# A change to a kernel

A Trainium2 kernel in raw Bass. Each change is traced through the code before it is run; then its result is given, and at the end why.

## The inputs

The reference program's inputs, by name, type and shape:

~~~text
L0_attn_x: float32 [2, 1024, 512]
L0_attn_w_q: float32 [512, 512]
L0_attn_w_k: float32 [512, 512]
L0_attn_w_v: float32 [512, 512]
L0_attn_w_o: float32 [512, 512]
L0_ffn_weight: float32 [512, 512]
L0_ffn_bias: float32 [512]
L0_ffn_ln_gamma: float32 [512]
L0_ffn_ln_beta: float32 [512]
~~~

## The kernel

This version passes the check below. Parts that the changes do not touch are left out, as marked.

~~~python
from contextlib import ExitStack
import concourse.bass as bass
from concourse import mybir
F32 = mybir.dt.float32
F16 = mybir.dt.float16
ALU = mybir.AluOpType
ACT = mybir.ActivationFunctionType
AX = mybir.AxisListType
BATCH, T, C, HEADS = 2, 1024, 512, 16
D = C // HEADS
P = 128
TILES = T // P
CC = C // P
HALF = 512
BLOCKS = T // HALF
GH = P // D
GROUPS = HEADS // GH
SETS = 3
LN_EPS = 1e-5
Q_EPS = 1e-5
W_SCALE = 64.0
QK_SCALE = 16.0
CTX_SCALE = 16.0
EXP_SCALE = float(D) ** -0.5 / (QK_SCALE * QK_SCALE)
MAX_SCALE = 2048.0
MASK_ROW = 3 * D
MAX_ROW = MASK_ROW + TILES
ROWS_A = MAX_ROW
ROWS_B = MAX_ROW + 2
STEPS = 48
ALL = BATCH * GROUPS
A_START, B_START = 6, 18
SUM_LAG, PV_LAG = 5, 7
P_PLACES = 4
A_ORDER = [(i, half) for i in range(TILES) for half in range(i // 4 + 1)]
A_UNITS = len(A_ORDER)
B_ORDER = [(half, j) for half in range(BLOCKS) for j in range(4 * half + 4)]
B_END = STEPS * (ALL + 1) + B_START + STEPS
LAST_STEP = B_END + PV_LAG + 6
O0_START = STEPS * ALL
O1_START = B_END - 20
CTX_STEPS = [B_START + STEPS * (g + 3) + 10 for g in range(GROUPS)]
def macaron(nc, x, w_q, w_k, w_v, w_o, w_f, bias, gamma, beta, cos_t, sin_t, ident_in, ident16_in,
            q_rows, k_rows, spread, out):
    ctx = ExitStack()
    with ctx:
        def sb(name, shape, dt):
            return ctx.enter_context(nc.sbuf_tensor(name, shape, dt))
        def sem(name):
            return ctx.enter_context(nc.semaphore(name))
        def each(name):
            return [sem(f"{name}{b}") for b in range(BATCH)]
        def dram(name, shape, dt):
            return nc.dram_tensor(name, shape, dt, kind="Internal").ap()
# ... lines 55 to 62 left out
        cos_s = sb("cos_s", [P, T], F32)
        sin_s = sb("sin_s", [P, T], F32)
        qst = sb("qst", [P, SETS, GH, T], F16)
        kst = sb("kst", [P, SETS, GH, T], F16)
        rhl = sb("rhl", [P, 2, 2, HALF], F16)
        t1 = sb("t1", [P, 2, HALF], F32)
# ... lines 69 to 72 left out
        ident16 = sb("ident16", [P, P], F16)
# ... lines 74 to 77 left out
        rot = sb("rot", [P, 2, HALF], F32)
# ... lines 79 to 84 left out
        rmax = sb("rmax", [P, HEADS * A_UNITS], F32)
        mparts = sb("mparts", [P, 2, 2, TILES], F16)
        mrows = sb("mrows", [2 * TILES, 2, P], F16)
        hold = sb("hold", [P, 12], F32)
        def flat(tile, n):
            part = tile[:, :, :] if n is None else tile[:, n, :, :]
            return part.rearrange("p h t -> p (h t)").bitcast(F32).rearrange("p (a b) -> p a b", a=4)
# ... lines 92 to 106 left out
        bank = [ctx.enter_context(nc.psum_tensor(f"bank{i}", [P, HALF], F32)) for i in range(8)]
        pa = bank[0:3]
# ... lines 109 to 111 left out
        pp = bank[7]
# ... lines 113 to 120 left out
        s_tables = sem("s_tables")
# ... lines 122 to 135 left out
        s_rstd = sem("s_rstd")
# ... lines 137 to 152 left out
        s_ffn3 = each("s_ffn3_")
        s_up3 = each("s_up3_")
        s_proj = sem("s_proj")
        s_rot = sem("s_rot")
        s_spread = [sem(f"s_spread{i}") for i in range(2)]
        s_rope = sem("s_rope")
        s_rh = sem("s_rh")
        s_rl = sem("s_rl")
        s_stack = [sem(f"s_stack{i}") for i in range(4)]
        s_qa = sem("s_qa")
        s_max = sem("s_max")
        s_mp = sem("s_mp")
        s_mtr = sem("s_mtr")
        s_mrows = sem("s_mrows")
# ... lines 167 to 175 left out
        s_cl = sem("s_cl")
        s_o = each("s_o")
        s_oup = each("s_oup")
# ... lines 179 to 185 left out
        block = ctx.enter_context(nc.Block())
        def proj_unit(k, lag=0):
            g, r = divmod(k - lag, STEPS)
            if 0 <= g < ALL and r % A_UNITS < 6:
                return g, r // A_UNITS, r % A_UNITS
        def proj_after(k, lag):
            u = proj_unit(k, lag)
            return u[:2] if u and u[2] == 5 else None
        def v_unit(k, lag=0):
            n, i = divmod(k - lag, 6)
            if 0 <= n < BATCH * TILES:
                return n // TILES, n % TILES, i
        def o_unit(k, lag=0):
            r, i = divmod(k - lag - O0_START, 12)
            if 0 <= r < TILES and i < 6:
                return 0, r, i
        def o_late(k, lag=0):
            r, i = divmod(k - lag - O1_START, 6)
            if 0 <= r < 4:
                return 1, r, i
        def a_unit(k):
            g, r = divmod(k - A_START, STEPS)
            if 1 <= g <= ALL:
                return g - 1, r // A_UNITS, *A_ORDER[r % A_UNITS]
        def max_head(k, lag):
            t = a_unit(k - lag)
            return t[:2] if t and t[2:] == A_ORDER[-1] else None
        def b_unit(k):
            g, r = divmod(k - B_START, STEPS)
            if 2 <= g < ALL + 2:
                half, j = B_ORDER[r // GH]
                q0 = max(half * HALF, j * P)
                return g - 2, r // GH, r % GH, half, j, q0, (half + 1) * HALF - q0
        def pv_step(k, lag):
            t = b_unit(k - lag)
            return (t[0], t[1], *t[3:]) if t and t[2] == 0 else None
        def ctx_half(k, lag=1):
            s = pv_step(k - lag, PV_LAG)
            return (s[0], s[2]) if s and s[3] == 4 * s[2] + 3 else None
# ... lines 225 to 228 left out
        X_STEP = [32 + n for n in range(4)] + [44 + n for n in range(4)]
        S3_STEP = [O0_START + 43, O0_START + 91]
        N3_STEP = [O0_START + 47, O0_START + 95]
        Y3_STEP = [O0_START + 55 + 2 * n for n in range(4)] + [O0_START + 97 + 2 * n for n in range(4)]
        F3_STEP = [O0_START + 65 + 4 * r for r in range(4)] + [O0_START + 107 + 4 * r for r in range(4)]
        def product_part(starts, k):
            for r, at in enumerate(starts):
                if at <= k < at + 3:
                    return r, k - at
        @block.sync
        def _(sp):
            def load_x(b, bl):
                sp.dma_start(rows[b][:, 4 * bl:4 * bl + 4, :],
                             x[b, bl * HALF:(bl + 1) * HALF, :].rearrange("(t p) c -> p t c", p=P)).then_inc(s_x[bl][b], 16)
            def load_w(i, w):
                sp.dma_start(stage[i], w.rearrange("(a p) o -> p a o", p=P)).then_inc(s_w[i], 16)
            def mask_rows(first_set, last_set):
                for stack, first, last, const in ((qst, MASK_ROW, MAX_ROW, q_rows), (kst, MASK_ROW, ROWS_B, k_rows)):
                    sp.dma_start(stack[first:last, first_set:last_set, :, :].rearrange("r s h t -> r (s h) t"),
                                 const.rearrange("r (a t) -> r a t", a=1).broadcast_to(
                                     [last - first, (last_set - first_set) * GH, T])).then_inc(s_rows[min(first_set, 1)], 16)
            def residual_out(b, bl):
                sp.wait_ge(s_up1[b], 4 * bl + 4)
                sp.dma_start(x1_dram[b][:, 4 * bl:4 * bl + 4, :], rows[b][:, 4 * bl:4 * bl + 4, :]).then_inc(s_x1out[bl][b], 16)
            def columns_out(bl):
                cols = slice(bl * HALF, (bl + 1) * HALF)
                sp.wait_ge(s_xl[1], 4 * bl + 4)
                sp.dma_start(xh_dram[:, :, cols], ch[:, :, cols]).then_inc(s_xout, 16)
                sp.dma_start(xl_dram[:, :, cols], cl[:, :, cols]).then_inc(s_xout, 16)
            def columns_in(bl):
                cols = slice(bl * HALF, (bl + 1) * HALF)
                sp.wait_ge(s_xout, 64)
                sp.wait_ge(s_proj, 4 * 3 + 2 * bl + 2)
                sp.dma_start(xh[:, :, cols], xh_dram[:, :, cols]).then_inc(s_xin[bl], 16)
                sp.dma_start(xl[:, :, cols], xl_dram[:, :, cols]).then_inc(s_xin[bl], 16)
            def context_out(g):
                sp.wait_ge(s_cl, 2 * g + 2)
                sp.dma_start(ch_dram[:, g, :], ch[:, g, :]).then_inc(s_cout[g], 16)
                sp.dma_start(cl_dram[:, g, :], cl[:, g, :]).then_inc(s_cout[g], 16)
            def context_in(bl):
                cols = slice(bl * HALF, (bl + 1) * HALF)
                for g in range(GROUPS):
                    sp.wait_ge(s_cout[g], 32)
                sp.wait_ge(s_proj, 4 * 7 + 2 * bl + 2)
                sp.dma_start(xh[:, :, cols], ch_dram[:, :, cols]).then_inc(s_cin[bl], 16)
                sp.dma_start(xl[:, :, cols], cl_dram[:, :, cols]).then_inc(s_cin[bl], 16)
            def store(b, r):
                sp.wait_ge(s_up3[b], r + 1)
                sp.dma_start(out[b, r * P:(r + 1) * P, :], resid[b][r // 4][:, r % 4, :]).then_inc(s_out, 16)
# ... lines 278 to 284 left out
            load_w(2, w_v)
            sp.dma_start(cos_s[:, :], cos_t).then_inc(s_tables, 16)
            sp.dma_start(sin_s[:, :], sin_t).then_inc(s_tables, 16)
            load_w(3, w_o)
            sp.wait_ge(s_wl, 2)
            mask_rows(0, 1)
            residual_out(0, 0)
            residual_out(0, 1)
            for k in range(LAST_STEP):
                if u := proj_after(k, 8):
                    g, m = u
                    n = 4 * g + m
                    sp.wait_ge(s_rl, n + 1)
                    if n >= 2:
                        g2, m2 = divmod(n - 2, 4)
                        sp.wait_ge(s_stack[m2], (g2 + 1) * 16)
                    low, again = (slice(0, 3, 2), 1) if m % 2 else (slice(0, 2), 2)
                    sp.dma_start(spread[n % 2, low].rearrange("a p t -> p a t"), rhl[:, n % 2, :, :]
                                 ).then_inc(s_spread[n % 2], 16)
                    sp.dma_start(spread[n % 2, again], rhl[:, n % 2, 0, :]).then_inc(s_spread[n % 2], 16)
                if u := proj_after(k, 11):
                    g, m = u
                    n = 4 * g + m
                    dst, cols = (kst if m % 2 else qst), slice(m // 2 * HALF, (m // 2 + 1) * HALF)
                    sp.wait_ge(s_spread[n % 2], (n // 2 + 1) * 32)
                    if g >= SETS:
                        sp.wait_ge(s_qb, STEPS * (g - SETS + 1))
                    sp.dma_start(dst[0:MASK_ROW, g % SETS, :, cols],
                                 spread[n % 2].rearrange("a (d h) t -> (a d) h t", h=GH)).then_inc(s_stack[m], 16)
                if e := max_head(k, 7):
                    g, h = e
                    n = GH * g + h
                    sp.wait_ge(s_mrows, n + 1)
                    sp.dma_start(qst[MAX_ROW:ROWS_B, g % SETS, h, :], mrows[:, n % 2, :]).then_inc(s_mdma[h], 16)
                for bl in range(BLOCKS):
                    if k == F1_STEP[4 * bl + 3] + 6:
                        residual_out(1, bl)
                    if k == X_STEP[4 * bl + 3] + 4:
                        columns_out(bl)
                    if k == STEPS * 3 + 20 + 24 * bl:
                        columns_in(bl)
                    if k == STEPS * 7 + 20 + 24 * bl:
                        context_in(bl)
                if k == X_STEP[7] + 4:
                    sp.wait_ge(s_wl, 4)
# ... lines 330 to 338 left out
                if k == B_END - STEPS + 4:
                    sp.wait_ge(s_qb, STEPS * 7)
                    for bl in range(BLOCKS):
                        sp.wait_ge(s_x1out[bl][1], 16)
# ... lines 343 to 352 left out
        def _(pool):
# ... lines 354 to 358 left out
            def rstd_of(b, bl, i):
                cols = slice(4 * bl, 4 * bl + 4)
                pool.wait_ge(s_var, i)
                pool.tensor_tensor(rstd[:, b, cols], var_e[:, b, cols], half_neg[:, :], ALU.pow).then_inc(s_rstd, 1)
            rstd_of(0, 0, 1)
            rstd_of(0, 1, 2)
            pool.wait_ge(s_bias, 32)
            pool.wait_ge(s_rstd, 2)
            pool.tensor_scalar(bias_rows[0:1, :], cf[0:1, :], -1.0, None, ALU.mult).then_inc(s_brow, 1)
            pool.wait_ge(s_brow, 1)
            pool.tensor_scalar(cf[32:33, :], cf[32:33, :], -1.0, None, ALU.mult).then_inc(s_brow, 1)
            pool.wait_ge(s_brow, 2)
            pool.tensor_copy(bias_rows[32:33, :], cf[32:33, :]).then_inc(s_brow, 1)
            pool.wait_ge(s_brow, 3)
            pool.tensor_tensor(bias_rows[32:33, :], cf[32:33, :], bias_rows[32:33, :], ALU.subtract).then_inc(s_brow, 1)
            pool.wait_ge(s_brow, 4)
            rstd_of(1, 0, 3)
            rstd_of(0, 0, 4)
            rstd_of(1, 1, 5)
            rstd_of(0, 1, 6)
            for k in range(LAST_STEP):
                for bl in range(BLOCKS):
                    if k == S2_STEP[bl] + 1:
                        rstd_of(1, bl, 7 + bl)
                    if k == S3_STEP[bl] + 1:
                        rstd_of(0, bl, 9 + bl)
                if u := proj_after(k, 3):
                    n = 4 * u[0] + u[1]
                    pool.wait_ge(s_rot, n + 1)
                    pool.tensor_tensor(t1[:, n % 2, :], t1[:, n % 2, :], rot[:, n % 2, :], ALU.add).then_inc(s_rope, 1)
                if u := proj_after(k, 7):
                    n = 4 * u[0] + u[1]
                    pool.wait_ge(s_rh, n + 1)
                    pool.tensor_tensor(rhl[:, n % 2, 1, :], t1[:, n % 2, :], rhl[:, n % 2, 0, :], ALU.subtract
                                       ).then_inc(s_rl, 1)
                if c := ctx_half(k, 5):
                    g, half = c
                    cols = slice(half * HALF, (half + 1) * HALF)
                    pool.wait_ge(s_ch, 2 * g + half + 1)
                    if g == 0:
                        pool.wait_ge(s_xout, 64)
                    if g >= GROUPS:
                        pool.wait_ge(s_cout[g - GROUPS], 32)
                    pool.tensor_tensor(cl[:, g % GROUPS, cols], cf[:, :], ch[:, g % GROUPS, cols], ALU.subtract).then_inc(s_cl, 1)
            rstd_of(1, 0, 11)
            rstd_of(1, 1, 12)
            pool.wait_ge(s_rstd, 12)
        @block.scalar
        def _(act):
            nc.scalar.preload_act_table_set("natural_log_exp_and_others")
            act.dma_start(ident[:, :], ident_in).then_inc(s_const, 16)
            act.dma_start(gam[:, :], gamma).then_inc(s_const, 16)
            act.dma_start(bet[:, :], beta).then_inc(s_const, 16)
            act.dma_start(ident16[:, :], ident16_in).then_inc(s_const, 16)
            act.dma_start(cf[0:1, :], bias).then_inc(s_bias, 16)
            act.dma_start(cf[32:33, :], bias).then_inc(s_bias, 16)
            def weight_high(i):
                act.wait_ge(s_w[i], 16)
                nc.scalar.activation(wh[:, i, :, :], stage[i], ACT.Copy, scale=W_SCALE).then_inc(s_wh, 1)
            def scale_shift(src, f_high, f_full, done):
                nc.scalar.activation(f_high, src[:, :], ACT.Identity, bias=bet[:, cc:cc + 1], scale=gam[:, cc:cc + 1])
                nc.scalar.activation(f_full, src[:, :], ACT.Identity, bias=bet[:, cc:cc + 1], scale=gam[:, cc:cc + 1]
                                     ).then_inc(done, 1)
            def columns1(b, n):
                nonlocal cc
                bl, cc = divmod(n, CC)
                act.wait_ge(s_ytr1[b], n + 1)
                if b:
                    act.wait_ge(s_fl1[0], n + 1)
                scale_shift(y1_bank[b][n], col_h[b][:, cc, bl * HALF:(bl + 1) * HALF], f1[b][bl][:, cc, :], s_f1[b])
            def columns3(b, n):
                nonlocal cc
                bl, cc = divmod(n, CC)
                act.wait_ge(s_ytr3[b], n + 1)
                if b:
                    act.wait_ge(s_ffn3[0], 4 * bl + 4)
                    act.wait_ge(s_pv, 12 * ALL)
                elif bl:
                    act.wait_ge(s_fl3[0], n - 3)
                scale_shift(y3_bank[b][n], xh[:, cc, bl * HALF:(bl + 1) * HALF], f3[b][bl][:, cc, :], s_f3[b])
            def x_high(b, n):
                bl, c2 = divmod(n, CC)
                act.wait_ge(s_xtr[b], n + 1)
                nc.scalar.activation(col_h[b][:, c2, bl * HALF:(bl + 1) * HALF], x_bank[b][n][:, :], ACT.Copy).then_inc(s_xh[b], 1)
# ... lines 443 to 452 left out
            for k in range(LAST_STEP):
# ... lines 454 to 463 left out
                if (v := v_unit(k, 1)) and v[2] == 5:
                    b, r, i = v
                    act.wait_ge(s_v[b], r + 1)
                    act.wait_ge(s_x1out[r // 4][b], 16)
                    nc.scalar.activation(rows[b][:, r, :], pv[r % 2][:, :], ACT.Copy, scale=1.0 / W_SCALE).then_inc(s_vs[b], 1)
                if t := b_unit(k):
                    g, st, h, half, j, q0, n = t
                    u = STEPS * g + GH * st + h
                    act.wait_ge(s_qb, u + 1)
                    if 12 * g + st >= P_PLACES:
                        act.wait_ge(s_pv, 12 * g + st + 1 - P_PLACES)
                    nc.scalar.activation(probs[:, st % P_PLACES, h, 0:n], pb[u % 2][:, 0:n], ACT.Exp,
                                         scale=EXP_SCALE).then_inc(s_eb, 1)
                if e := max_head(k, 6):
                    n = GH * e[0] + e[1]
                    act.wait_ge(s_mtr, n + 1)
                    if n >= 2:
                        g2, h2 = divmod(n - 2, GH)
                        act.wait_ge(s_mdma[h2], (g2 + 1) * 16)
                    nc.scalar.activation(mrows[:, n % 2, :], pp[0:2 * TILES, 0:P // 2].bitcast(F16), ACT.Copy).then_inc(s_mrows, 1)
                if u := proj_after(k, 6):
                    n = 4 * u[0] + u[1]
                    act.wait_ge(s_rope, n + 1)
                    if n >= 2:
                        act.wait_ge(s_spread[n % 2], (n // 2) * 32)
                    nc.scalar.activation(rhl[:, n % 2, 0, :], t1[:, n % 2, :], ACT.Copy).then_inc(s_rh, 1)
                if c := ctx_half(k, 0):
                    n = 2 * c[0] + c[1]
                    act.wait_ge(s_sum, 12 * c[0] + 4 + 8 * c[1])
                    if n:
                        act.wait_ge(s_cl, n)
                    nc.scalar.activation(cf[:, :], psum[:, :], ACT.Ln).then_inc(s_ln, 1)
                    act.wait_ge(s_ln, n + 1)
                    nc.scalar.activation(cf[:, :], cf[:, :], ACT.Exp, scale=-1.0).then_inc(s_rec, 1)
                if c := ctx_half(k, 4):
# ... lines 499 to 508 left out
        def _(dve):
            links = [0]
            def link(ins):
                links[0] += 1
                ins.then_inc(s_link, 1)
                dve.wait_ge(s_link, links[0])
            def statistics(b, bl, n, mul, add, src):
                for r in range(4):
                    last = nc.vector.bn_stats(stats[:, 4 * bl + r, :], src[:, r, :])
                    last = last.then_inc(s_link, 1)
                    links[0] += 1
                dve.wait_ge(s_link, links[0])
                nc.vector.memset(hold[:, n - 1:n], 0.0)
                for r in range(4 * bl, 4 * bl + 4):
                    nc.vector.bn_aggr(mv[:, b, r, :], stats[:, r, :]).then_inc(s_aggr, 1)
                dve.wait_ge(s_aggr, 4 * n)
                cols = slice(4 * bl, 4 * bl + 4)
                nc.vector.tensor_scalar(var_e[:, b, cols], mv[:, b, cols, 1], mul, add, ALU.mult, ALU.add).then_inc(s_var, 1)
            def normalize(b, bl, n, src, dst, done):
                dve.wait_ge(s_rstd, n)
                for r in range(4):
                    at = 4 * bl + r
                    nc.vector.tensor_scalar(dst[:, r, :], src[:, r, :], mv[:, b, at, 0:1], rstd[:, b, at:at + 1],
                                            ALU.subtract, ALU.mult).then_inc(done, 1)
            def f_low(n, f_full, f_high, f_lo, ready, done):
                bl, cc = divmod(n, CC)
                cols = slice(bl * HALF, (bl + 1) * HALF)
                dve.wait_ge(ready, n + 1)
                nc.vector.tensor_tensor(f_lo[:, cc, cols], f_full[bl][:, cc, :], f_high[:, cc, cols], ALU.subtract
                                        ).then_inc(done, 1)
            def ffn_update(r, banks, res, ready, done):
                dve.wait_ge(ready, r + 1)
                nc.vector.scalar_tensor_tensor(res[r // 4][:, r % 4, :], banks[r][:, :], -0.5, res[r // 4][:, r % 4, :],
                                               ALU.mult, ALU.add).then_inc(done, 1)
            def x_low(b, n):
                bl, cc = divmod(n, CC)
                dve.wait_ge(s_xh[b], n + 1)
                cols = slice(bl * HALF, (bl + 1) * HALF)
                nc.vector.tensor_tensor(col_l[b][:, cc, cols], x_bank[b][n][:, :], col_h[b][:, cc, cols], ALU.subtract
                                        ).then_inc(s_xl[b], 1)
            def attention_update(b, r):
                dve.wait_ge(s_o[b], r + 1)
                dve.wait_ge(s_x1in[b], 32)
                at = resid[b][r // 4][:, r % 4, :]
                nc.vector.scalar_tensor_tensor(at, o_bank[b][r][:, :], 1.0 / (CTX_SCALE * W_SCALE), at, ALU.mult, ALU.add
                                               ).then_inc(s_oup[b], 1)
            def weight_scale():
                dve.wait_ge(s_w[4], 16)
                nc.vector.tensor_reduce(sums[:, 0:1], wf_s, AX.XY, ALU.add, apply_absolute_value=True).then_inc(s_abs, 1)
            def ternary():
                dve.wait_ge(s_tot, 1)
                nc.vector.tensor_scalar(sums[:, 1:2], pp[:, 0:1], 1.0 / (C * C), Q_EPS, ALU.mult, ALU.add).then_inc(s_abs, 1)
                dve.wait_ge(s_abs, 2)
                nc.vector.tensor_scalar(sums[:, 2:3], sums[:, 1:2], 0.5, None, ALU.mult).then_inc(s_abs, 1)
                nc.vector.tensor_scalar(sums[:, 3:4], sums[:, 1:2], -0.5, None, ALU.mult).then_inc(s_abs, 1)
                dve.wait_ge(s_abs, 4)
                nc.vector.tensor_scalar(wtg, wf_s, sums[:, 2:3], None, ALU.is_gt).then_inc(s_abs, 1)
                dve.wait_ge(s_abs, 5)
                nc.vector.scalar_tensor_tensor(wt[:, :, :], wf_s, sums[:, 3:4], wtg, ALU.is_lt, ALU.subtract).then_inc(s_tern, 1)
            def weight_low(i, cc):
                dve.wait_ge(s_wh, i + 1)
                last = nc.vector.scalar_tensor_tensor(wl[:, i, cc, :], stage[i][:, cc, :], W_SCALE, wh[:, i, cc, :],
                                                      ALU.mult, ALU.subtract)
                if cc == CC - 1:
                    last.then_inc(s_wl, 1)
            TWICE = (1 + LN_EPS, LN_EPS * LN_EPS)
            ONCE = (1.0, LN_EPS)
# ... lines 576 to 608 left out
            for k in range(LAST_STEP):
# ... lines 610 to 625 left out
                for bl in range(BLOCKS):
# ... lines 627 to 632 left out
                    if k == S3_STEP[bl]:
                        dve.wait_ge(s_oup[0], 4 * bl + 4)
                        statistics(0, bl, 9 + bl, *TWICE, resid[0][bl])
                    if k == N3_STEP[bl]:
# ... lines 637 to 639 left out
                if t := a_unit(k):
                    g, h, i, half = t
                    u = k - A_START - STEPS
                    at = A_UNITS * (GH * (g % GROUPS) + h) + i + 4 * half
                    dve.wait_ge(s_qa, u + 1)
                    n = min(HALF, (i + 1) * P - half * HALF)
                    nc.vector.tensor_reduce(rmax[:, at:at + 1], pa[u % 3][:, 0:n], AX.X, ALU.max,
                                            negate=True).then_inc(s_max, 1)
                if u := proj_after(k, 1):
                    n = 4 * u[0] + u[1]
                    cols = slice(u[1] // 2 * HALF, (u[1] // 2 + 1) * HALF)
                    dve.wait_ge(s_proj, n + 1)
                    if n == 0:
                        dve.wait_ge(s_tables, 32)
                    if n >= 2:
                        dve.wait_ge(s_rl, n - 1)
                    nc.vector.tensor_tensor(t1[:, n % 2, :], pp[:, :], cos_s[:, cols], ALU.mult)
                for lag, first in ((1, 0), (2, P // 2)):
                    if u := proj_after(k, lag):
                        n, other = 4 * u[0] + u[1], P // 2 - first
                        cols = slice(u[1] // 2 * HALF, (u[1] // 2 + 1) * HALF)
                        last = nc.vector.tensor_tensor(rot[first:first + P // 2, n % 2, :], pp[other:other + P // 2, :],
                                                       sin_s[other:other + P // 2, cols], ALU.mult)
                        if first:
                            last.then_inc(s_rot, 1)
                if (o := o_unit(k, 1) or o_late(k, 1)) and o[2] == 5:
                    attention_update(o[0], o[1])
                if e := max_head(k, 1):
                    n = GH * e[0] + e[1]
                    s, at = n % 2, A_UNITS * (n % HEADS)
                    dve.wait_ge(s_max, A_UNITS * (n + 1))
                    if n >= 2:
                        dve.wait_ge(s_mtr, n - 1)
                    link(nc.vector.tensor_tensor(rmax[:, at + 4:at + 8], rmax[:, at + 4:at + 8],
                                                 rmax[:, at + 8:at + 12], ALU.min))
                    link(nc.vector.tensor_scalar(mparts[:, s, 0, :], rmax[:, at:at + 8], 1.0 / MAX_SCALE, None, ALU.mult))
                    nc.vector.scalar_tensor_tensor(mparts[:, s, 1, :], rmax[:, at:at + 8], 1.0 / MAX_SCALE,
                                                   mparts[:, s, 0, :], ALU.mult, ALU.subtract).then_inc(s_mp, 1)
                if c := ctx_half(k, 2):
                    n = 2 * c[0] + c[1]
# ... lines 680 to 701 left out
        def _(pe):
# ... lines 703 to 706 left out
            def transposed(dst, src, cc, done):
                for r in range(4):
                    last = nc.tensor.transpose(dst[:, r * P:(r + 1) * P], src[:, r, cc * P:(cc + 1) * P], ident[:, :])
                last.then_inc(done, 1)
            def product(dst, r, high, low, parts, done):
                for n in parts:
                    if n == 0:
                        last = nc.tensor.matmul(dst[:, :], ones16[:, :], bias_rows[:, :], start=True, stop=False)
                    else:
                        a, cc = divmod(n - 1, CC)
                        last = nc.tensor.matmul(dst[:, :], (high, low)[a][:, cc, r * P:(r + 1) * P], wt[:, cc, :],
                                                start=False, stop=(n == 2 * CC))
                if parts[-1] == 2 * CC:
                    last.then_inc(done, 1)
            def output_products(b, r, ns):
                high, low = ((xh, xl), (ch, cl))[b]
                for n in ns:
                    a, g = divmod(n, GROUPS)
                    last = nc.tensor.matmul(o_bank[b][r][:, :], (high, low)[PASSES[a][0]][:, g, r * P:(r + 1) * P],
                                            (wh, wl)[PASSES[a][1]][:, 3, g, :], start=(n == 0), stop=(n == 3 * GROUPS - 1))
                if ns[-1] == 3 * GROUPS - 1:
                    last.then_inc(s_o[b], 1)
            PASSES = [(0, 0), (1, 0), (0, 1)]
            THIRDS = [(0, 1, 2), (3, 4, 5), (6, 7, 8)]
# ... lines 731 to 743 left out
                transposed(x_bank[0][cc], y1[0][0], cc, s_xtr[0])
            xp, wp = (xh, xl), (wh, wl)
            evacuated = 0
            moved = 0
            for k in range(LAST_STEP):
                if k == 1:
                    pe.wait_ge(s_y2[0], 8)
                    for cc in range(CC):
                        transposed(x_bank[0][4 + cc], y1[0][1], cc, s_xtr[0])
                if t := b_unit(k):
# ... lines 754 to 758 left out
                        pe.wait_ge(s_eb, u - 1)
                    nc.tensor.matmul(pb[u % 2][:, 0:n], kst[0:ROWS_B, g % SETS, h, j * P:(j + 1) * P],
                                     qst[0:ROWS_B, g % SETS, h, q0:q0 + n], start=True, stop=True).then_inc(s_qb, 1)
                if t := a_unit(k):
                    g, h, i, half = t
                    u = k - A_START - STEPS
                    if h == 0:
                        for m in range(2 + 2 * (i // 4)):
                            pe.wait_ge(s_stack[m], (g + 1) * 16)
                        if g < 2:
                            pe.wait_ge(s_rows[g], 32)
                            pe.wait_ge(s_xl[1], 8)
                    if u >= 3:
                        pe.wait_ge(s_max, u - 2)
                    n = min(HALF, (i + 1) * P - half * HALF)
                    nc.tensor.matmul(pa[u % 3][:, 0:n], qst[0:ROWS_A, g % SETS, h, i * P:(i + 1) * P],
                                     kst[0:ROWS_A, g % SETS, h, half * HALF:half * HALF + n],
                                     start=True, stop=True).then_inc(s_qa, 1)
                if u := proj_unit(k):
                    g, m, i = u
                    if i == 0:
# ... lines 780 to 782 left out
                        if g == GROUPS:
                            pe.wait_ge(s_xin[m // 2], 32)
                        if evacuated:
                            pe.wait_ge(s_rot, evacuated)
                        if moved:
                            pe.wait_ge(s_mrows, moved)
                    og = g % GROUPS
                    for n in (2 * i, 2 * i + 1):
                        a, cc = divmod(n, CC)
                        xw, ww = PASSES[a]
                        last = nc.tensor.matmul(pp[:, :], wp[ww][:, m % 2, cc, og * P:(og + 1) * P],
                                                xp[xw][:, cc, m // 2 * HALF:(m // 2 + 1) * HALF],
                                                start=(n == 0), stop=(n == 3 * CC - 1))
                    if i == 5:
                        last.then_inc(s_proj, 1)
                        evacuated += 1
                if o := o_unit(k):
                    b, r, i = o
                    if i == 0:
                        pe.wait_ge(s_rot, evacuated)
                        pe.wait_ge(s_mrows, moved)
                        pe.wait_ge(s_wl, 4)
                        pe.wait_ge(s_cin[r // 4], 32)
                        if r:
                            pe.wait_ge(s_oup[0], r)
                    output_products(0, r, (2 * i, 2 * i + 1))
                if o := o_late(k):
                    b, r, i = o
                    if i == 0 and r == 0:
                        pe.wait_ge(s_mrows, moved)
                        pe.wait_ge(s_max, STEPS * ALL)
                        pe.wait_ge(s_cl, 2 * ALL - 1)
                        pe.wait_ge(s_oup[0], TILES)
                    if i == 0 and r >= 2:
                        pe.wait_ge(s_oup[1], r - 1)
                    output_products(1, r, (2 * i, 2 * i + 1))
                if v := v_unit(k):
# ... lines 820 to 834 left out
                for n in range(8):
# ... lines 836 to 848 left out
                    if k == Y3_STEP[n]:
                        pe.wait_ge(s_y3[0], 4 * (n // 4) + 4)
                        pe.wait_ge(s_max, STEPS * ALL)
                        if n in (2, 3, 6, 7):
                            pe.wait_ge(s_f3[0], n - 1)
                        elif n >= 4:
                            pe.wait_ge(s_up3[0], n - 1)
# ... lines 856 to 868 left out
                        if r % 4 >= 2:
                            pe.wait_ge(s_up3[0], r - 1)
                    product(f3_bank[0][r], r, xh, xl, THIRDS[i], s_ffn3[0])
                if e := max_head(k, 5):
                    n = GH * e[0] + e[1]
                    pe.wait_ge(s_rot, evacuated)
                    if k > O0_START:
                        pe.wait_ge(s_oup[0], (k - O0_START - 6) // 12 + 1)
                    pe.wait_ge(s_mp, n + 1)
                    if moved:
                        pe.wait_ge(s_mrows, moved)
                    nc.tensor.transpose(pp[0:2 * TILES, 0:P // 2].bitcast(F16),
                                        mparts[:, n % 2, :, :].rearrange("p a t -> p (a t)"),
                                        ident16[:, :]).then_inc(s_mtr, 1)
                    moved += 1
                if t := pv_step(k, SUM_LAG):
                    g, st, half, j, q0, n = t
                    pe.wait_ge(s_eb, STEPS * g + GH * (st + 1))
                    if st == 0 and g % GROUPS == 0:
                        pe.wait_ge(s_vs[g // GROUPS], TILES)
                    if j == 0 and (g or half):
                        pe.wait_ge(s_ln, 2 * g + half)
                    if g == 0 and st == 0:
                        pe.wait_ge(s_vs[1], TILES)
                    for h in range(GH):
                        last = nc.tensor.matmul(psum[h * D:(h + 1) * D, q0 - half * HALF:HALF], ones[:, 0:D],
# ... lines 895 to 940 left out
_INS = ["L0_attn_x", "L0_attn_w_q", "L0_attn_w_k", "L0_attn_w_v", "L0_attn_w_o", "L0_ffn_weight",
# ... lines 942 to 959 left out
def _by_halves(w):
    return w.reshape(GROUPS, GH, 2, D // 2, C).transpose(0, 2, 3, 1, 4).reshape(C, C)
def kernel(**inputs):
# ... lines 963 to 973 left out
    for name, a in named:
        arrays[f"in_{name}_dram"] = a
        args.append(nc.dram_tensor(f"in_{name}_dram", a.shape, _mybir.dt.from_np(a.dtype), kind="ExternalInput").ap())
    out = nc.dram_tensor("out_0_dram", (BATCH, T, C), F32, kind="ExternalOutput").ap()
    spread = nc.dram_tensor("spread", (2, 3, P, HALF), F16, kind="Internal").ap()
# ... lines 979 to 982 left out
~~~

## The check

Each version is built for the chip and then run in the instruction-level simulator with its race detector on. The run must end, and the outputs must be finite and agree with the reference within bounds. A version can fail by a data race, a semaphore race, a deadlock, NaN or inf, wrong values, a read of memory that it has not written, or a refusal by the build. The simulator fills memory that was never written with NaN and refuses most reads of bytes that still belong to an earlier tile. The race detector takes semaphore waits and drains, with what follows from them, as order. Queue order serves between TensorE's matmuls and transposes, except in the row-tile case below; on another engine it does not order a compute instruction's write after an earlier compute instruction's read, whatever the distance. It also counts as data races, when nothing orders them, two engines on one PSUM bank and 32-partition quadrant, reads included; two matmuls from different row tiles of one tiling mode into one bank and quadrant; and two Pool instructions in which different Q7 cores both read or both write the same 16 partitions, the cores being counted from each operand's start partition. A wait on an engine's compute instruction covers its earlier compute instructions. Most reads of SBUF or PSUM bytes last written under another tensor's name are refused, padding included.

## Change 1, to the kernel above

~~~diff
--- before.py
+++ after.py
@@ -29,9 +29,11 @@
 ROWS_B = MAX_ROW + 2
 STEPS = 48
 ALL = BATCH * GROUPS
-A_START, B_START = 6, 18
+A_START, B_START = 11, 20
 SUM_LAG, PV_LAG = 5, 7
 P_PLACES = 4
+SLOTS = [(0,), (1,), (2,), (3,), (4, 5), (6,), (7,), (8,), (9,), (10, 11)]
+MAX_PLACE = 5
 A_ORDER = [(i, half) for i in range(TILES) for half in range(i // 4 + 1)]
 A_UNITS = len(A_ORDER)
 B_ORDER = [(half, j) for half in range(BLOCKS) for j in range(4 * half + 4)]
@@ -153,6 +155,7 @@
         s_ffn3 = each("s_ffn3_")
         s_up3 = each("s_up3_")
         s_proj = sem("s_proj")
+        s_copy = sem("s_copy")
         s_rot = sem("s_rot")
         s_spread = [sem(f"s_spread{i}") for i in range(2)]
         s_rope = sem("s_rope")
@@ -186,11 +189,11 @@
         block = ctx.enter_context(nc.Block())
         def proj_unit(k, lag=0):
             g, r = divmod(k - lag, STEPS)
-            if 0 <= g < ALL and r % A_UNITS < 6:
+            if 0 <= g < ALL and r % A_UNITS < len(SLOTS):
                 return g, r // A_UNITS, r % A_UNITS
         def proj_after(k, lag):
             u = proj_unit(k, lag)
-            return u[:2] if u and u[2] == 5 else None
+            return u[:2] if u and u[2] == len(SLOTS) - 1 else None
         def v_unit(k, lag=0):
             n, i = divmod(k - lag, 6)
             if 0 <= n < BATCH * TILES:
@@ -207,6 +210,10 @@
             g, r = divmod(k - A_START, STEPS)
             if 1 <= g <= ALL:
                 return g - 1, r // A_UNITS, *A_ORDER[r % A_UNITS]
+        def a_bank(u):
+            return pa[(u + max(0, (u - MAX_PLACE) // A_UNITS)) % 3]
+        def max_bank(n):
+            return pa[(A_UNITS * (n + 1) + MAX_PLACE + n) % 3]
         def max_head(k, lag):
             t = a_unit(k - lag)
             return t[:2] if t and t[2:] == A_ORDER[-1] else None
@@ -229,8 +236,8 @@
         X_STEP = [32 + n for n in range(4)] + [44 + n for n in range(4)]
         S3_STEP = [O0_START + 43, O0_START + 91]
         N3_STEP = [O0_START + 47, O0_START + 95]
-        Y3_STEP = [O0_START + 55 + 2 * n for n in range(4)] + [O0_START + 97 + 2 * n for n in range(4)]
-        F3_STEP = [O0_START + 65 + 4 * r for r in range(4)] + [O0_START + 107 + 4 * r for r in range(4)]
+        Y3_STEP = [O0_START + 70 + 2 * n for n in range(4)] + [O0_START + 97 + 2 * n for n in range(4)]
+        F3_STEP = [O0_START + 80 + 4 * r for r in range(4)] + [O0_START + 107 + 4 * r for r in range(4)]
         def product_part(starts, k):
             for r, at in enumerate(starts):
                 if at <= k < at + 3:
@@ -291,7 +298,7 @@
             residual_out(0, 0)
             residual_out(0, 1)
             for k in range(LAST_STEP):
-                if u := proj_after(k, 8):
+                if u := proj_after(k, 11):
                     g, m = u
                     n = 4 * g + m
                     sp.wait_ge(s_rl, n + 1)
@@ -302,7 +309,7 @@
                     sp.dma_start(spread[n % 2, low].rearrange("a p t -> p a t"), rhl[:, n % 2, :, :]
                                  ).then_inc(s_spread[n % 2], 16)
                     sp.dma_start(spread[n % 2, again], rhl[:, n % 2, 0, :]).then_inc(s_spread[n % 2], 16)
-                if u := proj_after(k, 11):
+                if u := proj_after(k, 14):
                     g, m = u
                     n = 4 * g + m
                     dst, cols = (kst if m % 2 else qst), slice(m // 2 * HALF, (m // 2 + 1) * HALF)
@@ -311,7 +318,7 @@
                         sp.wait_ge(s_qb, STEPS * (g - SETS + 1))
                     sp.dma_start(dst[0:MASK_ROW, g % SETS, :, cols],
                                  spread[n % 2].rearrange("a (d h) t -> (a d) h t", h=GH)).then_inc(s_stack[m], 16)
-                if e := max_head(k, 7):
+                if e := max_head(k, 8):
                     g, h = e
                     n = GH * g + h
                     sp.wait_ge(s_mrows, n + 1)
@@ -321,9 +328,9 @@
                         residual_out(1, bl)
                     if k == X_STEP[4 * bl + 3] + 4:
                         columns_out(bl)
-                    if k == STEPS * 3 + 20 + 24 * bl:
+                    if k == STEPS * 3 + 24 + 24 * bl:
                         columns_in(bl)
-                    if k == STEPS * 7 + 20 + 24 * bl:
+                    if k == STEPS * 7 + 24 + 24 * bl:
                         context_in(bl)
                 if k == X_STEP[7] + 4:
                     sp.wait_ge(s_wl, 4)
@@ -382,11 +389,21 @@
                         rstd_of(1, bl, 7 + bl)
                     if k == S3_STEP[bl] + 1:
                         rstd_of(0, bl, 9 + bl)
-                if u := proj_after(k, 3):
+                if u := proj_after(k, 2):
                     n = 4 * u[0] + u[1]
-                    pool.wait_ge(s_rot, n + 1)
+                    cols = slice(u[1] // 2 * HALF, (u[1] // 2 + 1) * HALF)
+                    pool.wait_ge(s_copy, n + 1)
+                    if n == 0:
+                        pool.wait_ge(s_tables, 32)
+                    for first in (0, P // 2):
+                        other = P // 2 - first
+                        pool.tensor_tensor(rot[first:first + P // 2, n % 2, :], t1[other:other + P // 2, n % 2, :],
+                                           sin_s[other:other + P // 2, cols], ALU.mult).then_inc(s_rot, 1)
+                        pool.wait_ge(s_rot, 3 * n + (2 if first else 1))
+                    pool.tensor_tensor(t1[:, n % 2, :], t1[:, n % 2, :], cos_s[:, cols], ALU.mult).then_inc(s_rot, 1)
+                    pool.wait_ge(s_rot, 3 * n + 3)
                     pool.tensor_tensor(t1[:, n % 2, :], t1[:, n % 2, :], rot[:, n % 2, :], ALU.add).then_inc(s_rope, 1)
-                if u := proj_after(k, 7):
+                if u := proj_after(k, 9):
                     n = 4 * u[0] + u[1]
                     pool.wait_ge(s_rh, n + 1)
                     pool.tensor_tensor(rhl[:, n % 2, 1, :], t1[:, n % 2, :], rhl[:, n % 2, 0, :], ALU.subtract
@@ -466,6 +483,12 @@
                     act.wait_ge(s_v[b], r + 1)
                     act.wait_ge(s_x1out[r // 4][b], 16)
                     nc.scalar.activation(rows[b][:, r, :], pv[r % 2][:, :], ACT.Copy, scale=1.0 / W_SCALE).then_inc(s_vs[b], 1)
+                if u := proj_after(k, 1):
+                    n = 4 * u[0] + u[1]
+                    act.wait_ge(s_proj, n + 1)
+                    if n >= 2:
+                        act.wait_ge(s_rl, n - 1)
+                    nc.scalar.activation(t1[:, n % 2, :], pp[:, :], ACT.Copy).then_inc(s_copy, 1)
                 if t := b_unit(k):
                     g, st, h, half, j, q0, n = t
                     u = STEPS * g + GH * st + h
@@ -474,14 +497,14 @@
                         act.wait_ge(s_pv, 12 * g + st + 1 - P_PLACES)
                     nc.scalar.activation(probs[:, st % P_PLACES, h, 0:n], pb[u % 2][:, 0:n], ACT.Exp,
                                          scale=EXP_SCALE).then_inc(s_eb, 1)
-                if e := max_head(k, 6):
+                if e := max_head(k, 7):
                     n = GH * e[0] + e[1]
                     act.wait_ge(s_mtr, n + 1)
                     if n >= 2:
                         g2, h2 = divmod(n - 2, GH)
                         act.wait_ge(s_mdma[h2], (g2 + 1) * 16)
-                    nc.scalar.activation(mrows[:, n % 2, :], pp[0:2 * TILES, 0:P // 2].bitcast(F16), ACT.Copy).then_inc(s_mrows, 1)
-                if u := proj_after(k, 6):
+                    nc.scalar.activation(mrows[:, n % 2, :], max_bank(n)[0:2 * TILES, 0:P // 2].bitcast(F16), ACT.Copy).then_inc(s_mrows, 1)
+                if u := proj_after(k, 8):
                     n = 4 * u[0] + u[1]
                     act.wait_ge(s_rope, n + 1)
                     if n >= 2:
@@ -643,25 +666,8 @@
                     at = A_UNITS * (GH * (g % GROUPS) + h) + i + 4 * half
                     dve.wait_ge(s_qa, u + 1)
                     n = min(HALF, (i + 1) * P - half * HALF)
-                    nc.vector.tensor_reduce(rmax[:, at:at + 1], pa[u % 3][:, 0:n], AX.X, ALU.max,
+                    nc.vector.tensor_reduce(rmax[:, at:at + 1], a_bank(u)[:, 0:n], AX.X, ALU.max,
                                             negate=True).then_inc(s_max, 1)
-                if u := proj_after(k, 1):
-                    n = 4 * u[0] + u[1]
-                    cols = slice(u[1] // 2 * HALF, (u[1] // 2 + 1) * HALF)
-                    dve.wait_ge(s_proj, n + 1)
-                    if n == 0:
-                        dve.wait_ge(s_tables, 32)
-                    if n >= 2:
-                        dve.wait_ge(s_rl, n - 1)
-                    nc.vector.tensor_tensor(t1[:, n % 2, :], pp[:, :], cos_s[:, cols], ALU.mult)
-                for lag, first in ((1, 0), (2, P // 2)):
-                    if u := proj_after(k, lag):
-                        n, other = 4 * u[0] + u[1], P // 2 - first
-                        cols = slice(u[1] // 2 * HALF, (u[1] // 2 + 1) * HALF)
-                        last = nc.vector.tensor_tensor(rot[first:first + P // 2, n % 2, :], pp[other:other + P // 2, :],
-                                                       sin_s[other:other + P // 2, cols], ALU.mult)
-                        if first:
-                            last.then_inc(s_rot, 1)
                 if (o := o_unit(k, 1) or o_late(k, 1)) and o[2] == 5:
                     attention_update(o[0], o[1])
                 if e := max_head(k, 1):
@@ -744,7 +750,6 @@
                 transposed(x_bank[0][cc], y1[0][0], cc, s_xtr[0])
             xp, wp = (xh, xl), (wh, wl)
             evacuated = 0
-            moved = 0
             for k in range(LAST_STEP):
                 if k == 1:
                     pe.wait_ge(s_y2[0], 8)
@@ -759,6 +764,13 @@
                         pe.wait_ge(s_eb, u - 1)
                     nc.tensor.matmul(pb[u % 2][:, 0:n], kst[0:ROWS_B, g % SETS, h, j * P:(j + 1) * P],
                                      qst[0:ROWS_B, g % SETS, h, q0:q0 + n], start=True, stop=True).then_inc(s_qb, 1)
+                if e := max_head(k, MAX_PLACE + 1):
+                    n = GH * e[0] + e[1]
+                    pe.wait_ge(s_max, A_UNITS * (n + 1) + (MAX_PLACE - 2 if n + 1 < GH * ALL else 0))
+                    pe.wait_ge(s_mp, n + 1)
+                    nc.tensor.transpose(max_bank(n)[0:2 * TILES, 0:P // 2].bitcast(F16),
+                                        mparts[:, n % 2, :, :].rearrange("p a t -> p (a t)"),
+                                        ident16[:, :]).then_inc(s_mtr, 1)
                 if t := a_unit(k):
                     g, h, i, half = t
                     u = k - A_START - STEPS
@@ -768,10 +780,15 @@
                         if g < 2:
                             pe.wait_ge(s_rows[g], 32)
                             pe.wait_ge(s_xl[1], 8)
-                    if u >= 3:
+                    heads, turn = divmod(u - MAX_PLACE, A_UNITS)
+                    if heads > 0 and turn == 2:
+                        pe.wait_ge(s_mrows, heads)
+                    elif heads > 0 and turn < 2:
+                        pe.wait_ge(s_max, u - 1)
+                    elif u >= 3:
                         pe.wait_ge(s_max, u - 2)
                     n = min(HALF, (i + 1) * P - half * HALF)
-                    nc.tensor.matmul(pa[u % 3][:, 0:n], qst[0:ROWS_A, g % SETS, h, i * P:(i + 1) * P],
+                    nc.tensor.matmul(a_bank(u)[:, 0:n], qst[0:ROWS_A, g % SETS, h, i * P:(i + 1) * P],
                                      kst[0:ROWS_A, g % SETS, h, half * HALF:half * HALF + n],
                                      start=True, stop=True).then_inc(s_qa, 1)
                 if u := proj_unit(k):
@@ -783,24 +800,21 @@
                         if g == GROUPS:
                             pe.wait_ge(s_xin[m // 2], 32)
                         if evacuated:
-                            pe.wait_ge(s_rot, evacuated)
-                        if moved:
-                            pe.wait_ge(s_mrows, moved)
+                            pe.wait_ge(s_copy, evacuated)
                     og = g % GROUPS
-                    for n in (2 * i, 2 * i + 1):
+                    for n in SLOTS[i]:
                         a, cc = divmod(n, CC)
                         xw, ww = PASSES[a]
                         last = nc.tensor.matmul(pp[:, :], wp[ww][:, m % 2, cc, og * P:(og + 1) * P],
                                                 xp[xw][:, cc, m // 2 * HALF:(m // 2 + 1) * HALF],
                                                 start=(n == 0), stop=(n == 3 * CC - 1))
-                    if i == 5:
+                    if i == len(SLOTS) - 1:
                         last.then_inc(s_proj, 1)
                         evacuated += 1
                 if o := o_unit(k):
                     b, r, i = o
                     if i == 0:
-                        pe.wait_ge(s_rot, evacuated)
-                        pe.wait_ge(s_mrows, moved)
+                        pe.wait_ge(s_copy, evacuated)
                         pe.wait_ge(s_wl, 4)
                         pe.wait_ge(s_cin[r // 4], 32)
                         if r:
@@ -809,7 +823,7 @@
                 if o := o_late(k):
                     b, r, i = o
                     if i == 0 and r == 0:
-                        pe.wait_ge(s_mrows, moved)
+                        pe.wait_ge(s_mrows, GH * ALL)
                         pe.wait_ge(s_max, STEPS * ALL)
                         pe.wait_ge(s_cl, 2 * ALL - 1)
                         pe.wait_ge(s_oup[0], TILES)
@@ -849,6 +863,7 @@
                     if k == Y3_STEP[n]:
                         pe.wait_ge(s_y3[0], 4 * (n // 4) + 4)
                         pe.wait_ge(s_max, STEPS * ALL)
+                        pe.wait_ge(s_mrows, GH * ALL)
                         if n in (2, 3, 6, 7):
                             pe.wait_ge(s_f3[0], n - 1)
                         elif n >= 4:
@@ -869,18 +884,6 @@
                         if r % 4 >= 2:
                             pe.wait_ge(s_up3[0], r - 1)
                     product(f3_bank[0][r], r, xh, xl, THIRDS[i], s_ffn3[0])
-                if e := max_head(k, 5):
-                    n = GH * e[0] + e[1]
-                    pe.wait_ge(s_rot, evacuated)
-                    if k > O0_START:
-                        pe.wait_ge(s_oup[0], (k - O0_START - 6) // 12 + 1)
-                    pe.wait_ge(s_mp, n + 1)
-                    if moved:
-                        pe.wait_ge(s_mrows, moved)
-                    nc.tensor.transpose(pp[0:2 * TILES, 0:P // 2].bitcast(F16),
-                                        mparts[:, n % 2, :, :].rearrange("p a t -> p (a t)"),
-                                        ident16[:, :]).then_inc(s_mtr, 1)
-                    moved += 1
                 if t := pv_step(k, SUM_LAG):
                     g, st, half, j, q0, n = t
                     pe.wait_ge(s_eb, STEPS * g + GH * (st + 1))
~~~

### Trace

1. Hunks in order.
- Constants: `A_START, B_START = 11, 20`; new `SLOTS` (10 slots, 12 matmuls), `MAX_PLACE = 5`.
- New semaphore `s_copy`.
- `proj_unit`/`proj_after`: a projection spans 10 steps, `proj_after` keys on slot 9.
- New `a_bank(u)`, `max_bank(n)`: indices into `pa` (banks 0-2).
- `Y3_STEP`, `F3_STEP`: first four entries 15 steps later.
- SP: lags 8→11, 11→14, 7→8; `columns_in`/`context_in` at +24.
- Pool: takes over the rotation; reads `t1`, `sin_s`, `cos_s`, writes `rot`, `t1`; `s_rot` rises by 3 per unit; lag 7→9.
- ACT: new copy `pp`→`t1` with `s_copy`; `mrows` read from `max_bank(n)`; lags 7, 8.
- DVE: reduce reads `a_bank(u)`; rotation block removed with its waits on `s_proj`, `s_tables`, `s_rl`.
- PE: `moved` removed; max transpose moved into `max_bank(n)`; new waits in `a_unit`; projection and `o_unit` wait `s_copy`; `o_late` and Y3 wait `s_mrows >= 32`; old transpose block removed.

2. Projection and `pp`. `SLOTS` covers n = 0..11 once each, `start` at 0, `stop` at 11. ACT waits `s_proj >= n+1` before reading `pp`. PE waits `s_copy >= evacuated` before the next group and before `o_unit`. The removed `s_rl >= n-1` wait reappears on ACT, and `s_tables` on Pool. Both directions on `pp` are covered.

3. Bank rotation. `a_bank(u)` = (u + max(0,(u-5)//12)) % 3. For u = 0..16 it is u%3; u=14,15,16 give banks 2,0,1. `max_bank(0)` = (12+5+0)%3 = 2. u=17 gives 18%3 = 0, u=18 gives 1, u=19 gives 2.
- The transpose for n=0 falls at lag 6 after u=11, the step of u=17, and is issued before that unit. It overwrites bank 2, last read by the reduce of u=14. Its wait is `s_max >= 12+3 = 15`, which covers u=14.
- u=17 (turn 0) reuses bank 0 of u=15 and waits `s_max >= 16`. u=18 reuses bank 1 of u=16 and waits 17. u=19 reuses bank 2 after the ACT copy and waits `s_mrows >= 1`. u=20 has bank 0, last used by u=17, and waits 18.
- Middle, n=10: `max_bank` = (132+5+10)%3 = 0. u=134 has (134+10)%3 = 0, and the wait 132+3 = 135 covers it.
- Last, n=31: (384+5+31)%3 = 0; the wait is `s_max >= 384`, all reduces. Its ACT read is covered later by `s_mrows >= GH * ALL` at `o_late` and Y3. The previous use by n=30 is bank (372+5+30)%3 = 2, released to u=379 by `s_mrows >= 31`.
The rotation holds on all trips traced.

4. Step order of the max chain. DVE `mparts` at lag 1, PE transpose at lag 6, ACT copy at lag 7, SP DMA at lag 8. PE's wait on `s_mrows` at u=19 is lag 8, after ACT's lag 7. For g=0, h=3: u=47 is step 59+47 = 106, so the DMA is at 114. The B unit of group 0, h=3, is at 20+96+3 = 119. The B waits are in left-out lines 754-758 and cannot be checked.

5. Stack DMAs against `a_unit`. Projection m ends at step 12m+9, so the stack DMA at lag 14 is at 23, 35, 47, 59. The first A unit of g=0 is at 11+48 = 59 and needs m=0,1; i=4 is at step 63 and needs m=3. SP's chain for m=3 needs the PE projection of step 45, ACT at 46 and 53, Pool at 47 and 54, none of which sits behind PE step 63. For g=3, m=0, the DMA at 167 waits `s_qb >= 48`, reached at step 116+47 = 163. No cycle appears here.

6. `columns_in(0)` at step 168 waits `s_proj >= 14`, done at 144+12+9 = 165. `columns_in(1)` at 192 waits 16, done at 189; PE needs it at 192+24. `context_in` follows the same arithmetic at g=7. These close.

7. Legality of the new Pool operands. All are in SBUF, so the PSUM ban on GpSimd does not apply. Both inputs of each `rot` product start at `other`, and the output starts at `first`; the starts are 0 and 64. Whether the build accepts a GpSimd output start that differs from the input start, the Trainium skill does not say. The ACT copy from `pp` to `t1` is fp32 PSUM to SBUF, which is legal.

8. Pool instructions within one unit. Cores are counted from each operand's start partition, 16 partitions each.
- I1 (`first=0`): reads `t1[64:128]`, `sin_s[64:128]` on cores 0-3, writes `rot[0:64]`; then `wait_ge(s_rot, 3n+1)`.
- I2 (`first=64`): reads `t1[0:64]`, writes `rot[64:128]` on cores 0-3; wait `3n+2`.
- I3: `t1 *= cos`, cores 0-7; wait `3n+3`.
- I4: `t1 + rot`, increments `s_rope`, reads `rot[64:128]` on cores 4-7.
For n=0 the waits are 1, 2, 3; for n=31 they are 94, 95, 96. Each of I1-I4 is ordered after its predecessor.

9. Neighbours across units. Unit 0 ends its projection at step 9. Pool issues I1-I4 of n=0 at step 11 and the subtract S(0) (`rhl[..1..] = t1 - rhl[..0..]`) at step 18. I1 of n=1 comes at step 21+2 = 23, with S(0) directly before it. The question is what orders I1(1) after S(0).
- I1(1) waits only `s_copy >= 2`. That increment is ACT's copy of n=1 at step 22.
- That copy waits `s_proj >= 2`, and `if n >= 2` skips `s_rl`. For n=2 it waits `s_rl >= 1`, which is S(0), not S(1). In general it covers S(n-2), never S(n-1).
- ACT's earlier waits give `s_rope >= n` (lag 8 copy of n-1, step 17). That orders I4(n-1) before I1(n), but S(n-1) is issued after it.
- ACT's `s_spread` wait for n-1 covers S(n-3). PE's projection n waits `s_copy`, and `s_stack` covers only older units.
- No Pool wait on `s_rl` is printed.
So S(n-1) and I1(n) have no order. The Trainium skill, GPSIMD Engine Reference, states that consecutive Pool instructions are no barrier between cores.

10. Do S(0) and I1(1) conflict? S(0) reads `t1[:, 0, :]`, partitions 64-127 on cores 4-7. I1(1) reads `t1[64:128, 1, :]` and `sin_s[64:128]`, the same partitions on cores 0-3. The bytes differ (slot 0 against slot 1), but the check counts two Pool instructions in which different cores both read the same 16 partitions. Partitions 64-79 are read by core 4 in S(0) and core 0 in I1(1). The waits placed after I1 and I2 come too late for this pair. The writes, `rhl[0:64]` and `rot[0:64]`, are on matching cores. The finding is an unordered both-read pair, repeated for every n ≥ 1.

11. Remaining places. S(n) follows I4(n) through `s_rh`. `rot` slot reuse at n follows I4(n-2) through `s_rope`. `Y3_STEP[0]` = 384+70 = 454 lies after the last ACT copy at 442+7 = 449. The banks behind `y3_bank` and `o_bank` are in left-out lines. No space grows.

12. Weighing. Banks, counts and step order close. The one fault found is step 10: it is structural, independent of schedule, and first met at n=1, step 23, ahead of all A-unit and late-phase changes. The doubts are whether the detector applies the rule to different bytes of the same partitions, and the open legality point in step 7. The forecast is a data race between the Pool subtract of unit 0 and the first `rot` product of unit 1.

Verdict before the run: it fails with a data race (chance of passing: 22 in 100).

### Result

The version failed with a data race.

~~~text
RaceCondition: Serialization hazard (Pool instruction with Q7 core 4 reading SBUF partitions 64-79 then Pool instruction with Q7 core 0 reading SBUF partitions 64-79): the earlier instruction is Pool instruction #24 and engine Pool is only synchronized with Pool instructions through #23 when the current instruction issues; two Q7 cores both reading, or both writing, the same 16 SBUF partitions at the same time can corrupt data and hang the Pool engine (seen on trn2 hardware). Make the Pool engine wait for the earlier instruction's completion before it issues the current one.
Earlier instruction:
I-474 :  PL TensorTensor wait:S[s_rh]>=1 out=[dt.float16@rhl_set+512:[[2048, 128], [1, 512]]] in=[dt.float32@t1_set:[[1024, 128], [1, 512]], dt.float16@rhl_set:[[2048, 128], [1, 512]]] op=AluOpType.subtract  update:S[s_rl]++1
Current instruction:
I-476 :  PL TensorTensor wait:S[s_copy]>=2 out=[dt.float32@rot_set+512:[[1024, 64], [1, 512]]] in=[dt.float32@t1_set+66048:[[1024, 64], [1, 512]], dt.float32@sin_s_set+65536:[[1024, 64], [1, 512]]] op=AluOpType.mult  update:S[s_rot]++1
~~~

## Trying a fix

Steps 9 and 10 found it: instruction #24 (I-474) is unit 0's `s_rl` subtract, core 4; I-476 is unit 1's first `rot` product, core 0; both read partitions 64-79. The `s_cl` subtract can precede such a product equally unordered, and looped `rstd_of` can precede one too, so all three get waits.

~~~diff
--- before.py
+++ after.py
@@ -368,4 +368,5 @@
                 pool.wait_ge(s_var, i)
                 pool.tensor_tensor(rstd[:, b, cols], var_e[:, b, cols], half_neg[:, :], ALU.pow).then_inc(s_rstd, 1)
+                pool.wait_ge(s_rstd, i)
             rstd_of(0, 0, 1)
             rstd_of(0, 1, 2)
@@ -409,4 +410,5 @@
                     pool.tensor_tensor(rhl[:, n % 2, 1, :], t1[:, n % 2, :], rhl[:, n % 2, 0, :], ALU.subtract
                                        ).then_inc(s_rl, 1)
+                    pool.wait_ge(s_rl, n + 1)
                 if c := ctx_half(k, 5):
                     g, half = c
@@ -418,4 +420,5 @@
                         pool.wait_ge(s_cout[g - GROUPS], 32)
                     pool.tensor_tensor(cl[:, g % GROUPS, cols], cf[:, :], ch[:, g % GROUPS, cols], ALU.subtract).then_inc(s_cl, 1)
+                    pool.wait_ge(s_cl, 2 * g + half + 1)
             rstd_of(1, 0, 11)
             rstd_of(1, 1, 12)
~~~

Each full-width Pool instruction that may directly precede a half-width product is now complete before that product issues; the waits also cover the older `s_rope` add. The counts n + 1, 2 * g + half + 1 and i equal the increments already issued by Pool, so no cycle arises. No space grows. The remaining risk is a second fault in the moved late phases or left-out bank assignments, which the early stop hid. Chance of passing: 73 in 100.

The patched version passed the check.

The run confirms that the `s_rl` pair is now ordered; the patched version was not run on a chip. The Pool rotation stays. The `s_cl` and `s_rstd` waits were not tested alone. The try's "looped `rstd_of` can precede" rests on `S2_STEP`, a left-out line: the two `S3_STEP` calls, at 428 and 476, follow the last product at 383. The waits there and in the calls after the loop guard no product, and the failing run passed unit 0's products without the waits in the calls before the loop.

## Why change 1 failed

The deciding rule comes from the check: two unordered Pool instructions may not read, or write, the same 16 partitions from different Q7 cores, even where the bytes differ. Before the change, the subtract's printed loop neighbours on Pool all started at partition 0, so their cores matched, and the half-width products ran on DVE.

The message reports corruption and hangs on trn2.

The trace in hindsight. Steps 9 and 10 decided it, naming the exact pair, cores and partitions. Step 8 goes too far in "Each of I1-I4 is ordered after its predecessor": that holds for I2-I4 only, as step 9 shows. Steps 11 and 12 missed a second place: the `cl` subtract at step 20+96+12+7+5 = 140 falls between S(10) at 138 and I1(11) at 143, with no wait of Pool on `s_cl` in the printed lines; the patched version adds one. The doubts of steps 7 and 12 are settled: the build accepts differing start partitions, and the rule applies across different bytes. The recurrence "for every n ≥ 1" was not run, since the failing run stopped at the first pair. Steps 4 and 11 left the B waits, `y3_bank` and `o_bank` on left-out lines.

To carry over. When a change gives Pool an operand whose start partition differs from that of its neighbours, list every Pool instruction that can precede or follow it, across loop trips and from unrelated stages. For each pair in which different cores both read, or both write, the same 16 partitions, check that a wait before the later instruction covers the earlier one, even where the bytes differ.
